# Row-max transpose jobs scheduled up to two jobs later, with their own semaphores and a doubled partial-max buffer

A Trainium2 kernel in raw Bass, reviewed for correctness before it was run.

## The reference

~~~python
import numpy as np
import jax
import jax.numpy as jnp
def _softmax(x, axis=-1):
    return jax.nn.softmax(x, axis=axis)
def _gelu(x):
    return jax.nn.gelu(x, approximate=True)
def _silu(x):
    return jax.nn.silu(x)
def _sigmoid(x):
    return jax.nn.sigmoid(x)
def _layernorm(x, axis=-1, eps=1e-05):
    m = jnp.mean(x, axis=axis, keepdims=True)
    v = jnp.var(x, axis=axis, keepdims=True)
    return (x - m) / jnp.sqrt(v + eps)
def _scatter_add(tgt, idx, src, axis=0):
    return tgt.at[idx].add(src)
def _segment_sum(src, seg, n):
    return jax.ops.segment_sum(src, seg, n)
kernel_name = 'mk_conv_preact_d2_conv_nhwc768_r4_5d087d'
def setup_inputs(seed: int=0):
    np.random.seed(seed)
    _w = jnp.asarray
    def _rec_inputs():
        import jax
        import jax.numpy as jnp
        _gk = jax.random.key(seed)
        x = -0.0004039 + 1 * jax.random.normal(jax.random.fold_in(_gk, 1), (16, 32, 32, 192), jnp.float32)
        return x
    x = _rec_inputs()
    def _L0_conv_setup():
        import jax, jax.numpy as jnp
        import numpy as np
        NUM_HEADS = 12
        DIM = 192
        HEAD_DIM = DIM // NUM_HEADS
        SCALE = HEAD_DIM ** (-0.5)
        H, W = (32, 32)
        B = 16
        def get_rel_pos(q_size, k_size, rel_pos):
            q_coords = jnp.arange(q_size)[:, None] * max(k_size / q_size, 1.0)
            k_coords = jnp.arange(k_size)[None, :] * max(q_size / k_size, 1.0)
            rel = q_coords - k_coords + (k_size - 1) * max(q_size / k_size, 1.0)
            return rel_pos[rel.astype(jnp.int32)]
        key = jax.random.key(seed)
        ks = jax.random.split(key, 6)
        x = jax.random.normal(ks[0], (B, H, W, DIM), jnp.float32)
        w_qkv = jax.random.normal(ks[1], (3 * DIM, DIM), jnp.float32) * 0.02
        b_qkv = jnp.zeros((3 * DIM,), jnp.float32)
        w_proj = jax.random.normal(ks[2], (DIM, DIM), jnp.float32) * 0.02
        b_proj = jnp.zeros((DIM,), jnp.float32)
        rel_pos_h = jax.random.normal(ks[3], (2 * H - 1, HEAD_DIM), jnp.float32) * 0.02
        rel_pos_w = jax.random.normal(ks[4], (2 * W - 1, HEAD_DIM), jnp.float32) * 0.02
        return {'x': x, 'w_qkv': w_qkv, 'b_qkv': b_qkv, 'w_proj': w_proj, 'b_proj': b_proj, 'rel_pos_h': rel_pos_h, 'rel_pos_w': rel_pos_w}
    _L0_conv_all = _L0_conv_setup()
    _L0_conv_in = {k: v for k, v in _L0_conv_all.items() if k in ('w_qkv', 'b_qkv', 'w_proj', 'b_proj', 'rel_pos_h', 'rel_pos_w')}
    del _L0_conv_all
    def _L1_conv_setup():
        import jax, jax.numpy as jnp
        import numpy as np
        D_MODEL = 192
        D_HEAD = 16
        N_HEADS = D_MODEL // D_HEAD
        KERNEL = 7
        NEG_INF = -1e+30
        def make_neighbourhood_mask(kernel_h, kernel_w, canvas_h, canvas_w):
            h_ramp = jnp.arange(canvas_h)
            w_ramp = jnp.arange(canvas_w)
            h_pos, w_pos = jnp.meshgrid(h_ramp, w_ramp, indexing='ij')
            start_h = jnp.clip(h_pos - kernel_h // 2, 0, canvas_h - kernel_h)[..., None, None]
            end_h = start_h + kernel_h
            start_w = jnp.clip(w_pos - kernel_w // 2, 0, canvas_w - kernel_w)[..., None, None]
            end_w = start_w + kernel_w
            h_range = h_ramp.reshape(1, 1, canvas_h, 1)
            w_range = w_ramp.reshape(1, 1, 1, canvas_w)
            mask = (h_range >= start_h) & (h_range < end_h) & (w_range >= start_w) & (w_range < end_w)
            return mask.reshape(canvas_h * canvas_w, canvas_h * canvas_w)
        key = jax.random.key(seed)
        k1, k2, k3, k4, k5, k6 = jax.random.split(key, 6)
        x = jax.random.normal(k1, (2, 48, 48, D_MODEL), dtype=jnp.float32)
        registers = jax.random.normal(k2, (16, D_MODEL), dtype=jnp.float32)
        scale = 1.0 / np.sqrt(D_MODEL)
        qkv_w = jax.random.normal(k3, (3 * D_MODEL, D_MODEL), dtype=jnp.float32) * scale
        qkv_b = jax.random.normal(k4, (3 * D_MODEL,), dtype=jnp.float32) * 0.01
        out_w = jax.random.normal(k5, (D_MODEL, D_MODEL), dtype=jnp.float32) * scale
        out_b = jax.random.normal(k6, (D_MODEL,), dtype=jnp.float32) * 0.01
        return {'x': x, 'registers': registers, 'qkv_w': qkv_w, 'qkv_b': qkv_b, 'out_w': out_w, 'out_b': out_b}
    _L1_conv_all = _L1_conv_setup()
    _L1_conv_in = {k: v for k, v in _L1_conv_all.items() if k in ('registers', 'qkv_w', 'qkv_b', 'out_w', 'out_b')}
    del _L1_conv_all
    return {'x': x, 'L0_conv_w_qkv': _L0_conv_in['w_qkv'], 'L0_conv_b_qkv': _L0_conv_in['b_qkv'], 'L0_conv_w_proj': _L0_conv_in['w_proj'], 'L0_conv_b_proj': _L0_conv_in['b_proj'], 'L0_conv_rel_pos_h': _L0_conv_in['rel_pos_h'], 'L0_conv_rel_pos_w': _L0_conv_in['rel_pos_w'], 'L1_conv_registers': _L1_conv_in['registers'], 'L1_conv_qkv_w': _L1_conv_in['qkv_w'], 'L1_conv_qkv_b': _L1_conv_in['qkv_b'], 'L1_conv_out_w': _L1_conv_in['out_w'], 'L1_conv_out_b': _L1_conv_in['out_b']}
def reference(x, L0_conv_w_qkv, L0_conv_b_qkv, L0_conv_w_proj, L0_conv_b_proj, L0_conv_rel_pos_h, L0_conv_rel_pos_w, L1_conv_registers, L1_conv_qkv_w, L1_conv_qkv_b, L1_conv_out_w, L1_conv_out_b):
    import jax
    import jax.numpy as jnp
    def _L0_conv_ref(x, w_qkv, b_qkv, w_proj, b_proj, rel_pos_h, rel_pos_w):
        import jax, jax.numpy as jnp
        import numpy as np
        NUM_HEADS = 12
        DIM = 192
        HEAD_DIM = DIM // NUM_HEADS
        SCALE = HEAD_DIM ** (-0.5)
        H, W = (32, 32)
        B = 16
        def get_rel_pos(q_size, k_size, rel_pos):
            q_coords = jnp.arange(q_size)[:, None] * max(k_size / q_size, 1.0)
            k_coords = jnp.arange(k_size)[None, :] * max(q_size / k_size, 1.0)
            rel = q_coords - k_coords + (k_size - 1) * max(q_size / k_size, 1.0)
            return rel_pos[rel.astype(jnp.int32)]
        Bx = x.shape[0]
        S = H * W
        qkv = (x @ w_qkv.T + b_qkv).reshape(Bx, S, 3, NUM_HEADS, HEAD_DIM)
        qkv = jnp.transpose(qkv, (2, 0, 3, 1, 4)).reshape(3, Bx * NUM_HEADS, S, HEAD_DIM)
        q, k, v = (qkv[0], qkv[1], qkv[2])
        Rh = get_rel_pos(H, H, rel_pos_h)
        Rw = get_rel_pos(W, W, rel_pos_w)
        r_q = q.reshape(Bx * NUM_HEADS, H, W, HEAD_DIM)
        rel_h = jnp.einsum('bhwc,hkc->bhwk', r_q, Rh)
        rel_w = jnp.einsum('bhwc,wkc->bhwk', r_q, Rw)
        attn_bias = (rel_h[:, :, :, :, None] + rel_w[:, :, :, None, :]).reshape(Bx * NUM_HEADS, S, S)
        scores = q @ jnp.swapaxes(k, -1, -2) * SCALE + attn_bias
        attn = jax.nn.softmax(scores, axis=-1)
        out = attn @ v
        out = out.reshape(Bx, NUM_HEADS, H, W, HEAD_DIM)
        out = jnp.transpose(out, (0, 2, 3, 1, 4)).reshape(Bx, H, W, DIM)
        return out @ w_proj.T + b_proj
    def _L1_conv_ref(x, registers, qkv_w, qkv_b, out_w, out_b):
        import jax, jax.numpy as jnp
        import numpy as np
        D_MODEL = 192
        D_HEAD = 16
        N_HEADS = D_MODEL // D_HEAD
        KERNEL = 7
        NEG_INF = -1e+30
        def make_neighbourhood_mask(kernel_h, kernel_w, canvas_h, canvas_w):
            h_ramp = jnp.arange(canvas_h)
            w_ramp = jnp.arange(canvas_w)
            h_pos, w_pos = jnp.meshgrid(h_ramp, w_ramp, indexing='ij')
            start_h = jnp.clip(h_pos - kernel_h // 2, 0, canvas_h - kernel_h)[..., None, None]
            end_h = start_h + kernel_h
            start_w = jnp.clip(w_pos - kernel_w // 2, 0, canvas_w - kernel_w)[..., None, None]
            end_w = start_w + kernel_w
            h_range = h_ramp.reshape(1, 1, canvas_h, 1)
            w_range = w_ramp.reshape(1, 1, 1, canvas_w)
            mask = (h_range >= start_h) & (h_range < end_h) & (w_range >= start_w) & (w_range < end_w)
            return mask.reshape(canvas_h * canvas_w, canvas_h * canvas_w)
        n, h, w, _ = x.shape
        nh, e = (N_HEADS, D_HEAD)
        s = h * w
        r = registers.shape[0]
        qkv = x @ qkv_w.T + qkv_b
        qkv = qkv.reshape(n, h, w, 3, nh, e)
        qkv = qkv.transpose(3, 0, 4, 1, 2, 5).reshape(3, n, nh, s, e)
        q, k, v = (qkv[0], qkv[1], qkv[2])
        reg_kv = registers @ qkv_w[D_MODEL:].T + qkv_b[D_MODEL:]
        reg_kv = reg_kv.reshape(r, 2, nh, e).transpose(1, 2, 0, 3)
        reg_k = jnp.broadcast_to(reg_kv[0][None], (n, nh, r, e))
        reg_v = jnp.broadcast_to(reg_kv[1][None], (n, nh, r, e))
        k_cat = jnp.concatenate([k, reg_k], axis=-2)
        v_cat = jnp.concatenate([v, reg_v], axis=-2)
        mask = make_neighbourhood_mask(KERNEL, KERNEL, h, w)
        mask_cat = jnp.concatenate([mask, jnp.ones((s, r), dtype=bool)], axis=-1)
        scale = 1.0 / jnp.sqrt(jnp.asarray(e, dtype=x.dtype))
        scores = jnp.einsum('bnqe,bnke->bnqk', q, k_cat) * scale
        scores = jnp.where(mask_cat[None, None], scores, NEG_INF)
        attn = jax.nn.softmax(scores, axis=-1)
        o = jnp.einsum('bnqk,bnke->bnqe', attn, v_cat)
        o = o.transpose(0, 2, 1, 3).reshape(n, h, w, nh * e)
        return o @ out_w.T + out_b
    def _gn(v, G=32, eps=1e-05):
        B_, H_, W_, C_ = v.shape
        g = v.reshape(B_, H_, W_, G, C_ // G)
        m = jnp.mean(g, axis=(1, 2, 4), keepdims=True)
        s = jnp.var(g, axis=(1, 2, 4), keepdims=True)
        return ((g - m) / jnp.sqrt(s + eps)).reshape(v.shape)
    def _ln_c(v, eps=1e-06):
        m = jnp.mean(v, axis=-1, keepdims=True)
        s = jnp.var(v, axis=-1, keepdims=True)
        return (v - m) / jnp.sqrt(s + eps)
    def _ln_t(v, eps=1e-05):
        m = jnp.mean(v, axis=-1, keepdims=True)
        s = jnp.var(v, axis=-1, keepdims=True)
        return (v - m) / jnp.sqrt(s + eps)
    def _to_tokens(v):
        B_, H_, W_, C_ = v.shape
        return v.reshape(B_, H_ * W_, C_)
    def _from_tokens(t, like):
        return t.reshape(like.shape)
    x = x + _L0_conv_ref(_gn(x), L0_conv_w_qkv, L0_conv_b_qkv, L0_conv_w_proj, L0_conv_b_proj, L0_conv_rel_pos_h, L0_conv_rel_pos_w)
    x = x + _L1_conv_ref(_gn(x), L1_conv_registers, L1_conv_qkv_w, L1_conv_qkv_b, L1_conv_out_w, L1_conv_out_b)
    return x
_drawn_inputs = setup_inputs
def setup_inputs(seed=0):
    import zlib
    import numpy as np
    out = dict(_drawn_inputs(seed))
    spreads = {'L0_conv_b_qkv': (0.0, 0.1), 'L0_conv_b_proj': (0.0, 0.1)}
    factors = {'L0_conv_w_qkv': 8.0,
     'L0_conv_rel_pos_h': 8.0,
     'L0_conv_rel_pos_w': 8.0,
     'L1_conv_qkv_b': 5.846,
     'L1_conv_out_b': 5.48}
    for name, (base, spread) in spreads.items():
        noise = np.random.default_rng([zlib.crc32(name.encode()), seed]).standard_normal(out[name].shape)
        drawn = base * np.exp(spread * noise) if base else spread * noise
        out[name] = jnp.asarray(drawn.astype(out[name].dtype))
    for name, factor in factors.items():
        out[name] = (out[name] * factor).astype(out[name].dtype)
    return out
~~~

## The kernel before

This version passed the check below.

Parts that the change does not touch are left out, as marked.

~~~python
import concourse.bass as bass
from concourse import mybir
from contextlib import ExitStack
B, H, W, C = 16, 32, 32, 192
S = H * W
NH, D = 12, 16
G, GH = 3, 4
TT = S // 128
CH = C // 2
REG = 16
KW = S + 32
WIN = 7
EPS = 1e-5
BIG = 60000.0
ROWS_MAX = (96, 112)
ROWS = 113
GC = GH * D
CG = C // 32
RELS = 4
QD, VAR, SLOTS = S // 4, 4, 3
PHASES = (2 * G, G)
UNITS = (2 * G * TT, G * (TT + 1))
STEPS = (UNITS[0] * 2, G * (2 + TT * GH))
ITEMS = (GH * 4 * 2, GH * TT)
HALF_UNITS = (6, 9)
SCORES, JOBS = (4, 3), 3
JOB_BANKS = ((4, 5, 7), (3, 4, 5))
TAIL = 3
RING = 2
def is_image(image, n):
    return isinstance(image, int) and image == n
def start_row(q):
    return min(max(q - WIN // 2, 0), H - WIN)
def key_rows(qt):
    return start_row(4 * qt), start_row(4 * qt + 3) + WIN
def query_rows(kt):
    seen = [q for q in range(H) if start_row(q) <= 4 * kt + 3 and start_row(q) + WIN > 4 * kt]
    return seen[0], seen[-1] + 1
def max_jobs(layer, image, part):
    return [("max", layer, image, part, n) for n in range(ITEMS[layer] + 1)]
def rel_jobs(image, g):
    return [("rel", 0, image, g, n) for n in range(RELS)]
def stat_jobs(layer, image):
    return [("stat", layer, image, 0, n) for n in range(2)]
MOVES = ("fill", "ask")
def fill(image, phase):
    return "fill", 0, image, phase, 0
def ask(image, phase):
    return "ask", 0, image, phase, 0
def cost(job):
    return {"rel": 4, "stat": 1, "max": (7, 5)[job[1]]}[job[0]]
def evenly(jobs, first, end):
    total, at, placed = sum(cost(job) for job in jobs), 0, []
    for job in jobs:
        placed.append((first + at * (end - first) // total, job))
        at += cost(job)
    return placed
def plan(steps, placed):
    after, jobs = [[] for _ in range(steps)], []
    for place, job in sorted(placed, key=lambda p: p[0]):
        if job[0] in MOVES:
            after[place].append((0, job, None))
            continue
        before = jobs[len(jobs) - JOBS] if len(jobs) >= JOBS else None
        after[place].append((len(jobs), job, before))
        jobs.append(job)
    return after
def in_turn(*jobs):
    return plan(len(jobs), list(enumerate(jobs)))
def last_job(after):
    jobs = [job for entries in after for _, job, _ in entries if job[0] not in MOVES]
    return jobs[-1] if jobs else None
def plan_l0(image, i1, n0):
    if is_image(image, 0):
        placed = evenly(max_jobs(0, image, 1), 0, 13) + evenly(max_jobs(0, image, 2), 13, 28)
    else:
        placed = evenly(max_jobs(0, image, 2), 0, 20)
    placed += evenly(max_jobs(0, image, 3), 27, 45) + evenly(max_jobs(0, image, 4), 45, 61)
    placed += evenly(max_jobs(0, image, 5), 61, 77)
    placed += [(8 + n, job) for n, job in enumerate(rel_jobs(image, 2))]
    placed += [(16 * p - 33, ask(image, p)) for p in (3, 4, 5)] + [(16 * p - 32, fill(image, p)) for p in (3, 4, 5)]
    if i1 is not None:
        placed += evenly(max_jobs(1, i1, 0), 13, 32) + evenly(max_jobs(1, i1, 1), 77, 94)
    if n0 is not None:
        placed += [(40 + 10 * n, job) for n, job in enumerate(stat_jobs(0, n0))]
    return plan(STEPS[0], placed)
def plan_l1(image, i0, n0):
    last = [(65 + 5 * n, job) for n, job in enumerate(stat_jobs(1, i0) if i0 is not None else [])]
    if n0 is None:
        placed = evenly(max_jobs(1, image, 2), 34 if i0 is None else 5, 62)
        return plan(STEPS[1], placed + last + (evenly(max_jobs(1, image, 1), 0, 28) if i0 is None else []))
    placed = evenly(max_jobs(1, image, 2), 0, 25)
    placed += [(2 + n, job) for n, job in enumerate(rel_jobs(n0, 0))]
    placed += [(0, ask(n0, 0)), (5, fill(n0, 0)), (6, ask(n0, 1)), (6, fill(n0, 1))]
    placed += [(24 + n, job) for n, job in enumerate(rel_jobs(n0, 1))]
    placed += [(28, ask(n0, 2)), (28, fill(n0, 2))]
    placed += evenly(max_jobs(0, n0, 0) + max_jobs(0, n0, 1), 25, STEPS[1] - TAIL)
    return plan(STEPS[1], placed + last)
def first_phases(image, *more):
    first = max_jobs(0, image, 0)
    return in_turn(*[ask(image, p) for p in range(SLOTS)], *rel_jobs(image, 0), fill(image, 0), fill(image, 1),
                   *first[:20], *rel_jobs(image, 1), fill(image, 2), *first[20:], *more)
def block_stages(i0, i1, n0):
    if i1 is not None:
        yield "prep", 1, i1, []
    if i0 is not None:
        if n0 is not None:
            yield "stats", 0, n0, []
        yield "main", 0, i0, plan_l0(i0, i1, n0)
        yield "out", 0, i0, []
    else:
        yield "jobs", 1, i1, in_turn(*max_jobs(1, i1, 0))
    if n0 is not None:
        yield "prep", 0, n0, []
    if i0 is not None:
        yield "stats", 1, i0, []
    if i1 is not None:
        yield "main", 1, i1, plan_l1(i1, i0, n0)
        yield "out", 1, i1, []
# ... lines 120 to 130 left out
def attention_kernel(nc, x, wqkv0, bqkv0, wo0, bo0, relh, relw, regs, wqkv1, bqkv1, wo1, bo1, out):
    F32, F16 = mybir.dt.float32, mybir.dt.float16
    ALU, ACT, AX = mybir.AluOpType, mybir.ActivationFunctionType, mybir.AxisListType
    WQKV, BQKV, WO, BO = (wqkv0, wqkv1), (bqkv0, bqkv1), (wo0, wo1), (bo0, bo1)
# ... lines 135 to 137 left out
    with ctx:
        def sb(name, shape, dt=F32):
            return ctx.enter_context(nc.sbuf_tensor(name, shape, dt))
        def sem(name):
            return ctx.enter_context(nc.semaphore(name))
        def sems(name):
            return [sem(f"{name}_l0"), sem(f"{name}_l1")]
        AR = sb("AR", [128, SLOTS, VAR, 2, GH, QD], F16)
        K0 = sb("K0", [128, NH, S], F16)
        A1, K1 = sb("A1", [128, NH, S], F16), sb("K1", [128, NH, KW], F16)
        queries = nc.dram_tensor("queries", (G, 2, D, 4, GH, QD), F16).ap()
        biases = nc.dram_tensor("biases", (G, 2, 32, 2, 4, GH, QD), F16).ap()
        mid = nc.dram_tensor("mid", (B, 128, TT, C), F32).ap()
        V = [sb(f"V{n}", [128, TT, NH, D + 1]) for n in range(2)]
# ... lines 152 to 157 left out
        oraw = sb("oraw", [128, G, S])
        flat = oraw[:].rearrange("p g n -> p (g n)")
        HI = flat[:, 0:G * S // 2].bitcast(F16).rearrange("p (g n) -> p g n", g=G)
        LO = flat[:, G * S // 2:G * S].bitcast(F16).rearrange("p (g n) -> p g n", g=G)
        WT = [sb(f"WT{n}", [CH + 1, 2, 3 * C]) for n in range(2)]
        WOT = [sb(f"WOT{n}", [CH + 1, 2, C]) for n in range(2)]
        ident = sb("ident", [128, 128])
        gmat = sb("gmat", [CH, CH])
        Z = sb("Z", [128, 2, 2, 48, 4], F16)
        QA = sb("QA", [128, 2, GH, QD], F16)
        relhi, rello = (xn[:, n, :].bitcast(F16).rearrange("p (k h q) -> p k h q", k=2, h=GH) for n in range(2))
        xsum = sb("xsum", [128, 2, C])
        xsq = sb("xsq", [128, C])
        onecol = sb("onecol", [128, 1])
        st = sb("st", [CH, 2, 2])
        gs = sb("gs", [CH, 2, 2])
        nrm = sb("nrm", [CH, 4, 2])
        epsc = sb("epsc", [CH, 2])
        negh = sb("negh", [CH, 2])
        scratch = sb("scratch", [CH, 5])
        negone = sb("negone", [CH, 2])
        mx = sb("mx", [128, ITEMS[0] // 2, 2])
        mxc = [sb("mxc0", [128, ITEMS[0] // 2]), sb("mxc1", [128, ITEMS[1]])]
        mrow = [sb("mrow0", [ITEMS[0] // 2, SLOTS, 128], F16), sb("mrow1", [ITEMS[1], G, 128], F16)]
        rcp = sb("rcp", [128, 2, 4, NH])
        wnat = flat[0:GC, 0:9 * C].rearrange("p (m c) -> p m c", m=9)
        wonat = flat[0:GC, 9 * C:12 * C].rearrange("p (m c) -> p m c", m=3)
        rtab = flat[0:63, 12 * C:12 * C + 256].rearrange("p (k c) -> p k c", k=2)
        rnat = flat[:, 12 * C + 256:13 * C + 256]
        flip = flat[0:63, 14 * C + 64:14 * C + 127]
        oneh = probs[0:32, 0, :, :].bitcast(F16).rearrange("p m n -> p (m n)").rearrange("p (m n) -> p m n", m=4)
        mask = probs[0:32, 1, :, :].bitcast(F16).rearrange("p m n -> p (m n)").rearrange("p (m n) -> p m n", m=4)
        ones = xres[0:1, :, :].bitcast(F16).rearrange("p t c -> p (t c)")[:, 0:KW]
        rhi = xres[0:GC, 4, 0:48].bitcast(F16).rearrange("p (g n) -> p g n", g=G)
        regT = xres[0:CH + 1, 6:8, 0:128]
        rlo = xres[0:GC, 5, 0:48].bitcast(F16).rearrange("p (g n) -> p g n", g=G)
        ktmp = xres[:, 4, 64:128].bitcast(F16).rearrange("p (k n) -> p k n", k=2)
        P = ctx.enter_context(nc.psum_tensor("P", [128, 8, 512], F32))
        def banks(a, n, rows=128):
            return P[0:rows, a:a + n, :].rearrange("p b n -> p (b n)")
        xin_in, xres_in = sem("xin_in"), sem("xres_in")
        pool_steps = sems("pool_steps")
        stat_done = sems("stat_done")
        stat_used = sems("stat_used")
        nb_done = sems("nb_done")
        xT_done = sems("xT_done")
        xn_act, xn_dve = sems("xn_act"), sems("xn_dve")
        qk_done = sems("qk_done")
        hi_done, lo_done = sems("hi_done"), sems("lo_done")
        v_done = sems("v_done")
        vc_done = sems("vc_done")
        q_in = [sem(f"q_in_set{k}") for k in range(2)]
        k_in = [[sem(f"k_in_l{m}_set{k}") for k in range(2)] for m in range(2)]
        rel_done, relhi_done, rello_done = sem("rel_done"), sem("relhi_done"), sem("rello_done")
        queries_out = [sem(f"queries_out{g}") for g in range(G)]
        biases_out = [sem(f"biases_out{g}") for g in range(G)]
        qa_in = [sem(f"qa_in{g}") for g in range(G)]
        ar_in = [sem(f"ar_in{p}") for p in range(PHASES[0])]
        ones_done, ones_again = sems("ones_done"), sem("ones_again")
        mid_out, mid_in = sem("mid_out"), sem("mid_in")
        smax_done = sems("smax_done")
        smax_used = sems("smax_used")
        comb_done = sem("comb_done")
        mrow_in = [[sem(f"mrow_in{p}_l{n}") for p in range(PHASES[n])] for n in range(2)]
        st_done = sems("st_done")
        p_done = sems("p_done")
        pv_done = sems("pv_done")
        o_done = sems("o_done")
        ot_done = sems("ot_done")
        rcp_done = sems("rcp_done")
        on_done = sems("on_done")
        ob_done = sems("ob_done")
        obc_done = sems("obc_done")
        y_done = sems("y_done")
        res_done = sems("res_done")
        out_in = sem("out_in")
        PER_ITEMS = [PHASES[n] * (ITEMS[n] + 1) for n in range(2)]
        PER_Q, PER_K, PER_QA, PER_AR = 12 * 16, 12 * 16, 4 * 16, 6 * 16
        PER_QUERIES, PER_BIASES = 8 * 16, 4 * 16
        PER_MROW = (VAR * 16, 16)
        SUM_STEPS, POOL_STEPS = 3 * TT - 2, 3 * TT - 2 + 5
        ROWS_IN, KEYS_IN = (4 + NH - 1 + 12) * 16, 4 * 16
        w_in = sems("w_in")
        tab_in = sem("tab_in")
        scratch_zero = sem("scratch_zero")
        consts_done = sem("consts_done")
        rows_done = sem("rows_done")
        rows_in, keys_in = sem("rows_in"), sem("keys_in")
        onehot_done = sem("onehot_done")
        tr_done = sem("tr_done")
        wt_done = sem("wt_done")
        kb_done = sem("kb_done")
        tab_done = sem("tab_done")
        tabhi_done = sem("tabhi_done")
        regT_done = sem("regT_done")
        reg_done = sem("reg_done")
        reghi_done = sem("reghi_done")
        regkv_done = sem("regkv_done")
        dve_set = sem("dve_set")
        pool_chain = sem("pool_chain")
        block = ctx.enter_context(nc.Block())
        def qk_cols(t, k):
            return t[:, 0:2 * C].rearrange("p (g k c) -> p g k c", g=G, k=2)[:, :, k, :]
        def run_stages(eng, stage):
            for s in before_loop():
                stage(*s)
            with eng.Fori(1, B - 1) as i:
                for s in block_stages(i, i - 1, i + 1):
                    stage(*s)
            for s in after_loop():
                stage(*s)
        def consumed(job):
            kind, layer, image, part, n = job
            if kind == "rel":
                return rello_done, (image * G + part) * RELS + n + 1
            if kind == "stat":
                return stat_used[layer], image * 2 + n + 1
            return smax_used[layer], image * PER_ITEMS[layer] + part * (ITEMS[layer] + 1) + n + 1
        def rel_view(bank, n, operand):
            table, part = n // 2, 8 * (n % 2)
            t = operand[:, table, :, :].rearrange("p h (l w) -> p h l w", w=16)
            if table == 0:
                return bank.rearrange("p (l h w) -> p h l w", l=8, h=GH), t[:, :, part:part + 8, :]
            return bank.rearrange("p (w h l) -> p h l w", w=8, h=GH), t[:, :, :, part:part + 8]
        def rows_to_operands(queue, L, im, part, copies, done, take_wait=None):
            def wait(ready, groups):
                queue.wait_ge(ready[L], im * G + groups)
                if take_wait:
                    take_wait((hi_done, lo_done).index(ready) + (0 if groups == 1 else 2))
            for k, (lo, hi) in enumerate(((0, 1), (1, G))):
                for n, (dst, r, src) in enumerate(copies):
                    if n == 0:
                        wait(hi_done, hi)
                    elif src is LO and copies[n - 1][2] is HI:
                        wait(lo_done, hi)
                    for j in range(GH):
                        row = part * GC + D * j
                        queue.dma_start(dst[r:r + D, GH * lo + j:GH * hi:GH, 0:S],
                                        src[row:row + D, lo:hi, :]).then_inc(done[k], 16)
        def blocked(t):
            return t.rearrange("p (v l w) -> p l v w", v=2, w=16)
# ... lines 299 to 301 left out
        def _(sp):
            sp.dma_start(xin[:], x_t[0]).then_inc(xin_in, 16)
            for n in range(2):
# ... lines 305 to 314 left out
                if n == 0:
                    for k, t in enumerate((relh, relw)):
                        for copy in range(8):
                            sp.dma_start(rtab[:, k, copy * D:(copy + 1) * D], t).then_inc(tab_in, 16)
# ... lines 319 to 344 left out
            def biases_away(im, g):
                for s, (t, ready) in enumerate(((relhi, relhi_done), (rello, rello_done))):
                    sp.wait_ge(ready, (im * G + g + 1) * RELS)
                    for table in range(2):
                        sp.dma_start(biases[g, table, :, s].rearrange("k a h n -> k a (h n)"),
                                     t[:, table, :, :]).then_inc(biases_out[g], 16)
            def fill_slot(im, p):
                g, half = p // 2, p % 2
                if p >= SLOTS:
                    sp.wait_ge(st_done[0], im * STEPS[0] + (p - SLOTS + 1) * STEPS[0] // PHASES[0])
                else:
                    sp.wait_ge(biases_out[g], (im + 1) * PER_BIASES)
# ... lines 357 to 363 left out
            def operands_out(im):
                for g in range(G):
                    if g == 1:
                        query_blocks(im, 0)
                    if g == 1 and is_image(im, 0):
                        static_keys()
                    for s, (t, ready) in enumerate(((HI, hi_done), (LO, lo_done))):
                        sp.wait_ge(ready[0], im * G + g + 1)
                        for j in range(GH):
# ... lines 373 to 375 left out
            def moves(job):
                what, layer, image, part, n = job
                if what == "fill":
                    fill_slot(image, part)
# ... lines 380 to 437 left out
        def _(pool):
# ... lines 439 to 464 left out
            def static_rows():
# ... lines 466 to 477 left out
                R = WIN // 2
# ... lines 479 to 547 left out
        def _(act):
# ... lines 549 to 574 left out
            def stage(kind, L, im, after):
# ... lines 576 to 596 left out
                if kind == "main" and L == 0:
                    for step in range(STEPS[0]):
# ... lines 599 to 605 left out
                        high_parts(after[step], L)
                        if j and u and u % TT == 0:
                            phase_out(im, u // TT - 1)
                    phase_out(im, PHASES[0] - 1)
                if kind == "main" and L == 1:
                    step = 0
                    for g in range(G):
                        for u in range(TT + 1):
# ... lines 614 to 623 left out
                            if u == HALF_UNITS[0] + 1:
                                local_out(im, g, 0)
                            if u == 0 and g:
                                local_out(im, g - 1, 1)
                    local_out(im, G - 1, 1)
# ... lines 629 to 633 left out
            def high_parts(entries, L):
                for at, job, _ in entries:
                    if job[0] == "ask":
                        ask_queries(job[2], job[3])
                    if job[0] == "rel":
                        act.wait_ge(rel_done, consumed(job)[1])
                        src, dst = rel_view(P[:, JOB_BANKS[L][at % JOBS], :], job[4], relhi)
                        copy(dst, src).then_inc(relhi_done, 1)
            def ask_queries(im, p):
# ... lines 643 to 661 left out
        def _(dve):
            V_ = nc.vector
            V_.memset(xn[CH:CH + 1, :, :], 1.0)
            V_.memset(P[:, 6:8, :], 0.0)
            V_.memset(K0[96:97, :, :], 1.0)
            V_.memset(K1[0:64, :, S:KW], 0.0)
            V_.memset(K1[64:112, :, S:KW], 0.0)
            for n in range(2):
                V_.memset(V[n][:, :, :, D:D + 1], 1.0)
            V_.memset(Z[:], 0.0)
            V_.memset(vreg[:], 0.0).then_inc(dve_set, 1)
            dve.wait_ge(dve_set, 1)
            for j in range(GH):
                V_.memset(vreg[32 * j:32 * j + REG, :, 32 * j + D:32 * j + D + 1], 1.0).then_inc(dve_set, 1)
            dve.wait_ge(tab_done, 1)
            for k in range(2):
                V_.tensor_copy(ktmp[:, k, 0:63], P[:, 4 + k, 0:63]).then_inc(tabhi_done, 1)
            dve.wait_ge(tabhi_done, 2)
            for a in range(4):
                r = slice(32 * a, 32 * a + 32)
                for k, second in ((0, a // 2), (1, a % 2)):
                    y = slice(16 - 16 * second, 63 - 16 * second)
                    V_.tensor_copy(Z[r, k, 0, 0:47, a], P[r, 4 + k, y])
                    V_.tensor_tensor(Z[r, k, 1, 0:47, a], P[r, 4 + k, y], ktmp[r, k, y], ALU.subtract)
            V_.tensor_copy(regT[0:CH, :, :], P[0:CH, 4:6, 128:256]).then_inc(regT_done, 1)
            dve.wait_ge(reg_done, 1)
            V_.tensor_copy(rhi, P[0:GC, 0:G, 0:32]).then_inc(reghi_done, 1)
            dve.wait_ge(reghi_done, 1)
            V_.tensor_tensor(rlo, P[0:GC, 0:G, 0:32], rhi, ALU.subtract)
            for j in range(GH):
                r = slice(32 * j, 32 * j + 32)
                last = V_.tensor_copy(vreg[r, :, 32 * j:32 * j + D],
                                      P[r, 3, 0:C].rearrange("p (g c) -> p g c", g=G)[:, :, D * j:D * j + D])
            last.then_inc(regkv_done, 1)
            def low_parts(entries, L):
                for at, job, _ in entries:
                    what, layer, image, part, n = job
                    used, value = consumed(job)
                    bank = P[:, JOB_BANKS[L][at % JOBS], :]
                    if what == "rel":
                        dve.wait_ge(relhi_done, value)
                        (src, high), (_, low) = rel_view(bank, n, relhi), rel_view(bank, n, rello)
                        V_.tensor_tensor(low, src, high, ALU.subtract).then_inc(used, 1)
                    if what == "stat":
                        dve.wait_ge(stat_done[layer], value)
                        V_.tensor_copy((st, gs)[n][:].rearrange("p a b -> p (a b)"),
                                       bank[0:CH, 0:4]).then_inc(used, 1)
                    if what == "max":
                        dve.wait_ge(smax_done[layer], value)
                        if n == ITEMS[layer]:
                            slot = part % SLOTS if layer == 0 else part
                            rows_ = ITEMS[0] // 2 if layer == 0 else ITEMS[1]
                            V_.tensor_scalar(mrow[layer][:, slot, :], bank[0:rows_, 0:128], -1.0, None,
                                             ALU.mult).then_inc(used, 1)
                        elif layer == 0:
                            V_.reduce_max(mx[:, n // 2, n % 2:n % 2 + 1], bank, AX.X).then_inc(used, 1)
                            if n == ITEMS[0] - 1:
                                dve.wait_ge(used, value)
                                V_.tensor_reduce(mxc[0][:], mx[:], AX.X, ALU.max).then_inc(comb_done, 1)
                        else:
                            lo, hi = key_rows(n % TT)
                            V_.reduce_max(mxc[1][:, n:n + 1], bank[:, 0:W * (hi - lo) + REG],
                                          AX.X).then_inc(used, 1)
            def stage(kind, L, im, after):
                if kind == "prep":
                    dve.wait_ge(nb_done[L], im + 1)
                    for half in range(2):
                        dve.wait_ge(xT_done[L], im * 4 + 2 * half + 2)
                        dst, src = xn[0:CH, 1, 512 * half:512 * half + 512], P[0:CH, 2 + half, :]
                        if L == 0:
                            dst, src = blocked(dst), as_image(src)
                        V_.tensor_scalar(dst, src, nrm[:, 2, 1:2], nrm[:, 3, 1:2],
                                         ALU.mult, ALU.add).then_inc(xn_dve[L], 1)
                    for m, b in enumerate((6, 4, 0)):
                        dve.wait_ge(hi_done[L], im * G + m + 1)
                        V_.tensor_tensor(LO[:, m, :], banks(b, 2), HI[:, m, :],
                                         ALU.subtract).then_inc(lo_done[L], 1)
                for entries in after:
                    low_parts(entries, L)
                if kind == "out":
                    dve.wait_ge(pv_done[L], im * UNITS[L] + UNITS[L])
                    for q in range(2):
                        dve.wait_ge(ot_done[L], im * TT + 4 * q + 4)
                        src = P[:, 4 * q:4 * q + 4, 0:NH * 32].rearrange("p t (h r) -> p t h r", r=32)
                        V_.reciprocal(rcp[:, q, :, :], src[:, :, :, D]).then_inc(rcp_done[L], 1)
                        dve.wait_ge(rcp_done[L], im * 2 + q + 1)
                        V_.tensor_tensor(onorm[:, 4 * q:4 * q + 4, :].rearrange("p t (h d) -> p t h d", h=NH),
                                         src[:, :, :, 0:D],
                                         rcp[:, q, :, :].unsqueeze(3).broadcast_to((128, 4, NH, D)),
                                         ALU.mult).then_inc(on_done[L], 1)
                    acc = xres if L == 0 else xin
                    if L == 0:
                        dve.wait_ge(xres_in, im * 16 + 16)
                    else:
                        dve.wait_ge(mid_in, im * 16 + 16)
                    for b in range(4):
                        dve.wait_ge(y_done[L], im * 4 + b + 1)
                        y = P[:, 4 + b, 0:2 * C].rearrange("p (t c) -> p t c", t=2)
                        V_.tensor_tensor(acc[:, 2 * b:2 * b + 2, :], y, acc[:, 2 * b:2 * b + 2, :],
                                         ALU.add).then_inc(res_done[L], 1)
            run_stages(dve, stage)
        @block.tensor
        def _(pe):
# ... lines 765 to 787 left out
            for g in range(G):
                chunks(P[0:GC, g, 0:32], lambda k, s: qk_cols(WT[1][0:k, s, :], 1)[:, g, :],
                       lambda k, s: regT[0:k, s, 0:32])
            chunks(P[:, 3, 0:C], lambda k, s: regT[0:k, s, :],
                   lambda k, s: WT[1][0:k, s, 2 * C:3 * C]).then_inc(reg_done, 1)
            pe.wait_ge(regkv_done, 1)
            def project(L, im):
# ... lines 795 to 805 left out
                y_read()
                if L == 1 and not is_image(im, 0):
                    pe.wait_ge(res_done[1], im * 4)
                for m, b in enumerate((6, 4, 0)):
                    for half in range(2):
                        if m == 0:
                            pe.wait_ge(xn_act[L], im * 2 + half + 1)
                            pe.wait_ge(xn_dve[L], im * 2 + half + 1)
                        last = chunks(P[:, b + half, :], lambda k, s: WT[L][0:k, s, 128 * m:128 * m + 128],
                                      lambda k, s: xn[0:k, s, half * 512:(half + 1) * 512])
                    last.then_inc(qk_done[L], 1)
                for n, b in enumerate((2, 3, 6, 7)):
                    if n == 2:
                        pe.wait_ge(lo_done[L], im * G + 1)
                    for t in (2 * n, 2 * n + 1):
                        last = chunks(P[:, b, (t % 2) * C:(t % 2 + 1) * C],
                                      lambda k, s: xn[0:k, s, 128 * t:128 * t + 128],
                                      lambda k, s: WT[L][0:k, s, 2 * C:3 * C])
                    last.then_inc(v_done[L], 1)
                unread_qkv.append((L, im))
            unread_y, unread_qkv, again = [], [], [0]
            def y_read():
                while unread_y:
                    yl, yi = unread_y.pop()
                    pe.wait_ge(res_done[yl], yi * 4 + 4)
            def banks_read(k):
# ... lines 832 to 838 left out
            def run_job(bank, job, before):
                what, layer, image, part, n = job
                if before:
                    pe.wait_ge(*consumed(before))
                if what == "stat":
                    if n == 0:
                        pe.wait_ge(pool_steps[layer], image * POOL_STEPS + SUM_STEPS)
                        for c in range(2):
                            for k in range(2):
                                last = mm(bank[0:CH, 2 * c + k:2 * c + k + 1], xsum[:, k, c * CH:(c + 1) * CH],
                                          onecol[:], start=True, stop=True)
                    else:
                        pe.wait_ge(*consumed(job[:4] + (0,)))
                        last = mm(bank[0:CH, 0:4], gmat[:], st[:].rearrange("p a b -> p (a b)"),
                                  start=True, stop=True)
                    last.then_inc(stat_done[layer], 1)
                    return
                if what == "rel":
# ... lines 857 to 862 left out
                    for b in range(8):
                        line = 8 * (n % 2) + b
                        rhs = q[:, :, :, line] if table else q[:, :, line, :]
                        for s in range(2):
                            lhs = Z[:, table, s, 15 - line:47 - line, :].rearrange("p x a -> p (x a)")
                            last = mm(bank[:, 64 * b:64 * b + 64], lhs, rhs, start=(s == 0), stop=(s == 1))
                    last.then_inc(rel_done, 1)
                    return
                if n == 0 and layer == 0:
                    if part in (0, 2):
                        pe.wait_ge(k_in[0][part // 2], (image + 1) * PER_K)
                    if is_image(image, 0):
                        pe.wait_ge(keys_in, KEYS_IN)
                    pe.wait_ge(ar_in[part], (image + 1) * PER_AR)
                if n == 0 and layer == 1 and part < 2:
                    pe.wait_ge(q_in[part], (image + 1) * PER_Q)
                    pe.wait_ge(k_in[1][part], (image + 1) * PER_K)
                if n == ITEMS[layer]:
                    if layer == 0:
                        pe.wait_ge(comb_done, image * PHASES[0] + part + 1)
                        last = nc.tensor.transpose(bank[0:ITEMS[0] // 2, 0:128], mxc[0][:], ident[:])
                    else:
                        pe.wait_ge(*consumed(job[:4] + (n - 1,)))
                        last = nc.tensor.transpose(bank[0:ITEMS[1], 0:128], mxc[1][:], ident[:])
                elif layer == 0:
                    c, j, q, half = n // 16, n // 4 % 4, n // 2 % 2, n % 2
                    h = GH * (part // 2) + j
                    for v in (2 * half, 2 * half + 1):
                        last = mm(bank[:, QD * (v % 2):QD * (v % 2) + QD],
                                  AR[0:ROWS_MAX[0], part % SLOTS, v, c, j, 128 * q:128 * q + 128],
                                  K0[0:ROWS_MAX[0], h, QD * v:QD * v + QD], start=True, stop=True)
                else:
                    h, qt = GH * part + n // TT, n % TT
                    lo, hi = key_rows(qt)
                    cols = W * (hi - lo)
                    lhs = A1[0:ROWS_MAX[1], h, 128 * qt:128 * qt + 128]
                    mm(bank[:, 0:cols], lhs, K1[0:ROWS_MAX[1], h, W * lo:W * hi], start=True, stop=True)
                    last = mm(bank[:, cols:cols + REG], lhs, K1[0:ROWS_MAX[1], h, S:S + REG], start=True, stop=True)
                last.then_inc(smax_done[layer], 1)
            def run_jobs(entries, L):
                for at, job, before in entries:
                    if job[0] not in MOVES:
                        banks_read(2)
                        run_job(P[:, JOB_BANKS[L][at % JOBS], :], job, before)
            def jobs_read(after):
                job = last_job(after)
                if job:
                    pe.wait_ge(*consumed(job))
            def attend_global(im, after):
                y_read()
                if is_image(im, 0):
                    pe.wait_ge(rows_in, ROWS_IN)
                    pe.wait_ge(out_in, 16)
                def use(u):
                    p, kt = u // TT, u % TT
                    pe.wait_ge(p_done[0], im * STEPS[0] + 2 * u + 2)
                    if u == 0:
                        banks_read(2)
                    elif kt == 0:
                        pe.wait_ge(o_done[0], im * PHASES[0] + p)
                    for j in range(GH):
                        last = mm(P[32 * j:32 * j + D + 1, 6, :], V[0][:, kt, GH * (p // 2) + j, :],
# ... lines 925 to 948 left out
            def attend_local(im, after):
                y_read()
                ends, step = [], 0
                def use(full):
# ... lines 953 to 963 left out
                    else:
                        lo, hi = (W * r for r in query_rows(u - 1))
                        for half in range(2):
                            a, b = max(lo, 512 * half), min(hi, 512 * half + 512)
                            for j in range(GH if a < b else 0):
                                last = mm(P[32 * j:32 * j + D + 1, 6 + half, a - 512 * half:b - 512 * half],
# ... lines 970 to 972 left out
                for full in range(UNITS[1]):
# ... lines 974 to 976 left out
                    for j in range(GH if u else 2):
                        if step >= SCORES[1]:
                            pe.wait_ge(p_done[1], im * STEPS[1] + step - SCORES[1] + 1)
                        if step < 2:
                            banks_read(step)
                        bank, h = P[:, step % SCORES[1], :], GH * g + j
                        if u == 0:
                            for jj in range(GH):
                                last = mm(bank[32 * jj:32 * jj + 32, :], K1[0:ROWS, GH * g + jj, S:KW],
                                          A1[0:ROWS, GH * g + jj, 512 * j:512 * j + 512], start=True, stop=True)
                        else:
                            lo, hi = (W * r for r in query_rows(u - 1))
                            last = mm(bank[:, 0:hi - lo], K1[0:ROWS, h, 128 * (u - 1):128 * u],
                                      A1[0:ROWS, h, lo:hi], start=True, stop=True)
                        last.then_inc(st_done[1], 1)
# ... lines 992 to 998 left out
            def deliver(L, im):
                for t in range(TT):
# ... lines 1001 to 1005 left out
                    last.then_inc(ot_done[L], 1)
                if L == 0 or not (isinstance(im, int) and im + 2 >= B):
                    pe.wait_ge(ones_done[L], im + 1)
                for q in range(2):
# ... lines 1010 to 1044 left out
_INS = ["x", "L0_conv_w_qkv", "L0_conv_b_qkv", "L0_conv_w_proj", "L0_conv_b_proj", "L0_conv_rel_pos_h",
        "L0_conv_rel_pos_w", "L1_conv_registers", "L1_conv_qkv_w", "L1_conv_qkv_b", "L1_conv_out_w",
        "L1_conv_out_b"]
def kernel(**inputs):
# ... lines 1049 to 1054 left out
    for name in _INS:
        a = _np.ascontiguousarray(inputs[name])
        arrays[f"in_{name}_dram"] = a
        args.append(nc.dram_tensor(f"in_{name}_dram", a.shape, _mybir.dt.from_np(a.dtype), kind="ExternalInput").ap())
    out = nc.dram_tensor("out_0_dram", (B, H, W, C), _mybir.dt.float32, kind="ExternalOutput").ap()
# ... lines 1060 to 1063 left out
~~~

## The change

At the end of each phase, a job transposes the collected row maxima, and the tensor engine has to wait for the vector engine's last reductions before it can run. The change lets that job slip behind as many as two later jobs, so the tensor engine has work while the reductions finish. The transposes get their own `row_done` and `row_used` counters, because they no longer complete in line with the ordinary max items. `mx` gets two halves chosen by phase parity, so the next layer-0 phase can begin reducing before the previous transpose has been taken.

~~~diff
--- before.py
+++ after.py
@@ -54,11 +54,24 @@
     for job in jobs:
         placed.append((first + at * (end - first) // total, job))
         at += cost(job)
     return placed
+def is_row(job):
+    return job[0] == "max" and job[4] == ITEMS[job[1]]
+def rows_later(placed):
+    for at in [n for n, (_, job) in enumerate(placed) if is_row(job)][::-1]:
+        to, passed = at, 0
+        while passed < 2 and to + 1 < len(placed):
+            follower = placed[to + 1][1]
+            if placed[to + 1][0] > placed[at][0] + 2 or is_row(follower) or follower[1] == 1 and placed[at][1][1] == 1 and follower[0] == "max":
+                break
+            to, passed = to + 1, passed + (follower[0] not in MOVES)
+        row = placed.pop(at)
+        placed.insert(to, (placed[to - 1][0] if to > at else row[0], row[1]))
+    return placed
 def plan(steps, placed):
     after, jobs = [[] for _ in range(steps)], []
-    for place, job in sorted(placed, key=lambda p: p[0]):
+    for place, job in rows_later(sorted(placed, key=lambda p: p[0])):
         if job[0] in MOVES:
             after[place].append((0, job, None))
             continue
         before = jobs[len(jobs) - JOBS] if len(jobs) >= JOBS else None
@@ -175,9 +188,9 @@
         epsc = sb("epsc", [CH, 2])
         negh = sb("negh", [CH, 2])
         scratch = sb("scratch", [CH, 5])
         negone = sb("negone", [CH, 2])
-        mx = sb("mx", [128, ITEMS[0] // 2, 2])
+        mx = sb("mx", [128, 2, ITEMS[0] // 2, 2])
         mxc = [sb("mxc0", [128, ITEMS[0] // 2]), sb("mxc1", [128, ITEMS[1]])]
         mrow = [sb("mrow0", [ITEMS[0] // 2, SLOTS, 128], F16), sb("mrow1", [ITEMS[1], G, 128], F16)]
         rcp = sb("rcp", [128, 2, 4, NH])
         wnat = flat[0:GC, 0:9 * C].rearrange("p (m c) -> p m c", m=9)
@@ -214,10 +227,10 @@
         qa_in = [sem(f"qa_in{g}") for g in range(G)]
         ar_in = [sem(f"ar_in{p}") for p in range(PHASES[0])]
         ones_done, ones_again = sems("ones_done"), sem("ones_again")
         mid_out, mid_in = sem("mid_out"), sem("mid_in")
-        smax_done = sems("smax_done")
-        smax_used = sems("smax_used")
+        smax_done, row_done = sems("smax_done"), sems("row_done")
+        smax_used, row_used = sems("smax_used"), sems("row_used")
         comb_done = sem("comb_done")
         mrow_in = [[sem(f"mrow_in{p}_l{n}") for p in range(PHASES[n])] for n in range(2)]
         st_done = sems("st_done")
         p_done = sems("p_done")
@@ -230,9 +243,9 @@
         obc_done = sems("obc_done")
         y_done = sems("y_done")
         res_done = sems("res_done")
         out_in = sem("out_in")
-        PER_ITEMS = [PHASES[n] * (ITEMS[n] + 1) for n in range(2)]
+        PER_ITEMS = [PHASES[n] * ITEMS[n] for n in range(2)]
         PER_Q, PER_K, PER_QA, PER_AR = 12 * 16, 12 * 16, 4 * 16, 6 * 16
         PER_QUERIES, PER_BIASES = 8 * 16, 4 * 16
         PER_MROW = (VAR * 16, 16)
         SUM_STEPS, POOL_STEPS = 3 * TT - 2, 3 * TT - 2 + 5
@@ -271,9 +284,11 @@
             if kind == "rel":
                 return rello_done, (image * G + part) * RELS + n + 1
             if kind == "stat":
                 return stat_used[layer], image * 2 + n + 1
-            return smax_used[layer], image * PER_ITEMS[layer] + part * (ITEMS[layer] + 1) + n + 1
+            if is_row(job):
+                return row_used[layer], image * PHASES[layer] + part + 1
+            return smax_used[layer], image * PER_ITEMS[layer] + part * ITEMS[layer] + n + 1
         def rel_view(bank, n, operand):
             table, part = n // 2, 8 * (n % 2)
             t = operand[:, table, :, :].rearrange("p h (l w) -> p h l w", w=16)
             if table == 0:
@@ -706,19 +721,19 @@
                         dve.wait_ge(stat_done[layer], value)
                         V_.tensor_copy((st, gs)[n][:].rearrange("p a b -> p (a b)"),
                                        bank[0:CH, 0:4]).then_inc(used, 1)
                     if what == "max":
-                        dve.wait_ge(smax_done[layer], value)
+                        dve.wait_ge((row_done if is_row(job) else smax_done)[layer], value)
                         if n == ITEMS[layer]:
                             slot = part % SLOTS if layer == 0 else part
                             rows_ = ITEMS[0] // 2 if layer == 0 else ITEMS[1]
                             V_.tensor_scalar(mrow[layer][:, slot, :], bank[0:rows_, 0:128], -1.0, None,
                                              ALU.mult).then_inc(used, 1)
                         elif layer == 0:
-                            V_.reduce_max(mx[:, n // 2, n % 2:n % 2 + 1], bank, AX.X).then_inc(used, 1)
+                            V_.reduce_max(mx[:, part % 2, n // 2, n % 2:n % 2 + 1], bank, AX.X).then_inc(used, 1)
                             if n == ITEMS[0] - 1:
                                 dve.wait_ge(used, value)
-                                V_.tensor_reduce(mxc[0][:], mx[:], AX.X, ALU.max).then_inc(comb_done, 1)
+                                V_.tensor_reduce(mxc[0][:], mx[:, part % 2, :, :], AX.X, ALU.max).then_inc(comb_done, 1)
                         else:
                             lo, hi = key_rows(n % TT)
                             V_.reduce_max(mxc[1][:, n:n + 1], bank[:, 0:W * (hi - lo) + REG],
                                           AX.X).then_inc(used, 1)
@@ -897,9 +912,9 @@
                     cols = W * (hi - lo)
                     lhs = A1[0:ROWS_MAX[1], h, 128 * qt:128 * qt + 128]
                     mm(bank[:, 0:cols], lhs, K1[0:ROWS_MAX[1], h, W * lo:W * hi], start=True, stop=True)
                     last = mm(bank[:, cols:cols + REG], lhs, K1[0:ROWS_MAX[1], h, S:S + REG], start=True, stop=True)
-                last.then_inc(smax_done[layer], 1)
+                last.then_inc((row_done if is_row(job) else smax_done)[layer], 1)
             def run_jobs(entries, L):
                 for at, job, before in entries:
                     if job[0] not in MOVES:
                         banks_read(2)
~~~

## The check

The check is the build for the chip, then a run in the instruction-level simulator with its race detector on. The run must end, and the outputs must be finite and agree with the reference within bounds. The ways it can end:

A. it passes
B. a data race: two accesses to the same memory (SBUF, PSUM or DRAM) that nothing orders, a PSUM bank conflict among them
C. a semaphore race: a wait that different increments can meet, or an increment or clear that is not ordered with a wait and can change what the wait sees
D. deadlock or hang: instructions wait on each other for ever, whether the build finds the cycle, the simulator stops, or the run times out
E. NaN or inf turns up in an output or on the way
F. wrong values: finite, but they differ from the reference by more than the check allows
G. a read of memory that was never written or still holds another tile's data, or an access out of bounds
H. the build refuses the kernel: no space, an operand or instruction that the hardware rules do not allow, or a check of the builder such as low-precision accumulation
I. the chip stops the program with an error

## The review, before the run

**Plan order.** `rows_later` works from the last row to the first. It moves each row right and gives it the place of the follower it lands behind (`placed[to - 1][0]` after the pop). Places stay non-decreasing, so `after` and the index `at` agree. PE, ACT and DVE all take their bank from the same `at % JOBS`. No row passes another row, so both counters stay monotone.

**Deadlock by lateness.** A layer-0 row must precede the first step of its phase, at 16 steps per phase.
- Image 0: phase 1 goes from 12 to 13 (needed at 16). Phase 2 stays at place 27, behind two phase-3 items (needed at 32).
- Other images: phase 2 stays at 19, behind two layer-1 items.
- Phase 3 goes 44→45 (needed at 48), phase 4 goes 60→61 (64), and phase 5 goes 76→77 (80) where layer-1 items follow it.
- In `plan_l1`, the next image's phase 0 goes 60→62 behind one item, and its phase 1 stays at 97.
- Layer-1 phase 2 goes 24→25 behind two `rel` jobs (needed at 68).
- Layer-1 phase 0 goes 31→33 and passes `fill(4)`, which waits for 32 score steps. That row is needed only in the later layer-1 main stage, so no cycle forms.

A passed phase-3 or phase-4 item waits on `ar_in`. Its fill sits at place 16 or 32 and needs only 16 or 32 score steps, which are already issued. Phase 5's row passes layer-1 phase-1 items waiting on `q_in[1]`. Those items already stood before step 80, and their operands come from the earlier layer-1 `prep`.

**Counts.** `PER_ITEMS` is now 6·32 = 192 and 3·32 = 96. `smax_used` is indexed by `part * ITEMS[layer] + n + 1`, with rows excluded. PE increments `row_done` once per row, DVE increments `row_used` once per row, and both are compared with `image * PHASES[layer] + part + 1`. The layer-1 wait `consumed(job[:4] + (n - 1,))` gives item 31's count. `dve.wait_ge(used, value)` before the combine still names item 31.

**`mx`.** DVE may now run items 0 and 1 of phase p+1 before row p, but they write the other half. The same half returns at p+2. By then DVE has waited on `row_done` for p, and PE signalled that after `comb_done` for p. Six phases per image keep parity alternating across images.

**`mxc`.** `mxc[0]` is single. Its next write comes at item 31 of the next phase, while the row slips at most two jobs, so DVE has passed `row_done` first. For `mxc[1]`, any layer-1 item would overwrite a column. The condition `follower[1] == 1 and placed[at][1][1] == 1 and follower[0] == "max"` stops the row there.

**`mrow`.** Layer 0 reuses a slot three phases later. PE reaches that row only after the scores of the slot's previous phase, which needed the slot's DMA. Layer 1 reuses its slot in the next image.

**PSUM banks.** `before` is computed from the moved list, so each reuse waits on `consumed` of the job three earlier, row or item. `jobs_read` waits for the last job. DVE consumes in list order, and the kernel already relies on such ordering, for example one `dve_set` increment after many memsets.

**Shapes.** `mx[:, part % 2, :, :]` is [128, 16, 2] reduced to [128, 16]; the item target is [128, 1]. Values and dtypes are unchanged.

**Space.** `mx` grows from 128 to 256 bytes per partition. By the visible tensors, with guesses for the hidden ones, the total is near 211,000 bytes. The Trainium skill's SBUF page leaves about 208 KiB (212,992) on trn2. That is tight but fits. Four more semaphores are needed.

**Least trust.** The DMA that waits for a finished `mrow` is not shown. If it uses `consumed(job)`, it follows the change. If it spells out the old `smax_used` count, it would hang or read early. The helper's use elsewhere makes the first far likelier.

A 0.86, B 0.03, C 0.01, D 0.04, E 0.005, F 0.02, G 0.005, H 0.025, I 0.005

Forecast: A

## The result

The version passed the check. It also gave the right result on a Trainium2 chip.

## An earlier try

An earlier version of this change deadlocked:

~~~text
DeadlockException: Deadlock detected!
simulate(): machine quiescent with 17 timeline(s) still parked — deadlock:
  core 0 I-13926: parked on SemWait { wait: SyncWait { sync_type: semaphore, id: 172, ant_name: Some("mrow_in2_l1"), wait_mode: sem_ge_imm, wait_value: Some(240), wait_reg: None }, receive_overhead_ns: 12 }
  core 0 I-1426: parked on SemWait { wait: SyncWait { sync_type: semaphore, id: 107, ant_name: Some("stat_used_l1"), wait_mode: sem_ge_imm, wait_value: Some(32), wait_reg: None }, receive_overhead_ns: 35 }
  core 0 I-1428: parked on DeviceAcquire { device: Engine { engine: Pool, component: WAIT_STAGE }, role: OTHER, parts: DeviceParts { mask: 65535, mode: 0 } }
  core 0 I-1430: parked on DeviceAcquire { device: Engine { engine: Pool, component: WAIT_STAGE }, role: OTHER, parts: DeviceParts { mask: 65535, mode: 0 } }
  core 0 I-1432: parked on DeviceAcquire { device: Engine { engine: Pool, component: WAIT_STAGE }, role: OTHER, parts: DeviceParts { mask: 65535, mode: 0 } }
  core 0 I-1434: parked on DeviceAcquire { device: Engine { engine: Pool, component: WAIT_STAGE }, role: OTHER, parts: DeviceParts { mask: 65535, mode: 0 } }
[cut]
~~~

From that version to this one:

~~~diff
--- before.py
+++ after.py
@@ -56,19 +56,19 @@
         at += cost(job)
     return placed
 def is_row(job):
     return job[0] == "max" and job[4] == ITEMS[job[1]]
 def rows_later(placed):
     for at in [n for n, (_, job) in enumerate(placed) if is_row(job)][::-1]:
         to, passed = at, 0
         while passed < 2 and to + 1 < len(placed):
             follower = placed[to + 1][1]
-            if is_row(follower) or follower[1] == 1 and placed[at][1][1] == 1 and follower[0] == "max":
+            if placed[to + 1][0] > placed[at][0] + 2 or is_row(follower) or follower[1] == 1 and placed[at][1][1] == 1 and follower[0] == "max":
                 break
             to, passed = to + 1, passed + (follower[0] not in MOVES)
         row = placed.pop(at)
         placed.insert(to, (placed[to - 1][0] if to > at else row[0], row[1]))
     return placed
 def plan(steps, placed):
     after, jobs = [[] for _ in range(steps)], []
     for place, job in rows_later(sorted(placed, key=lambda p: p[0])):
         if job[0] in MOVES:
~~~

## Which parts matter

Each of these was run through the same check:

- the change without its part at lines 710 to 710 (from `dve.wait_ge(smax_done[layer], value)`) of the kernel before: failed with a data race ("PsumBankConflict: PSUM bank conflict (core 0): PE WRITE(P) and the earlier DVE READ(P) both use PSUM bank 5, partitions 0-31, and nothing orders them: the earlier instruction is DVE instruction #87 and engine PE is only synchronized with DVE instructions through #86. Two engines may not access one 2048-byte PSUM bank within the same 32-partition quadrant at the same time, reads included and whether or not their bytes overlap (here partitions 0-15 on DVE and 0-15 on PE): the bank is one single-ported RAM per partition and the hardware does not arbitrate. ")
- the change without its part at lines 717 to 901 (from `V_.reduce_max(mx[:, n // 2, n % 2:n % 2 + 1], bank, AX.X).then_inc(use`) of the kernel before: was refused by the build ("AssertionError: tensor_reduce output free size mismatch: expected 1 elements per partition for axis=X, but output has 2 elements. Input shape: (128, 512), output shape: (128, 1, 2) /   line 777, in _: run_stages(dve, stage) /   line 276, in run_stages: stage(*s)")

## Why

**How late a row may go.** This is the place that decides, and the earlier try shows it. That try lacked only `placed[to + 1][0] > placed[at][0] + 2`.

- Its deadlock report has a wait on `mrow_in2_l1` for 240. With `PER_MROW` 16 for layer 1, that is the fifteenth delivery, so image 14, phase 2. It also has a wait on `stat_used_l1` for 32, which is 15·2 + 2: the second `stat` job of image 15.
- Image 14 as layer 1 with image 15 as layer 0 and no `n0` is the drained block after the loop. There `plan_l1` spreads phase 2 with `evenly(max_jobs(1, image, 2), ... 5, 62)`. The row has 160 of 165 cost units before it, so its place is 5 + 160·57//165 = 60. Its only followers are the `stat` jobs at 65 and 70. Unbounded, the row took place 70.
- Layer 1 has 34 steps per group (2 + 8·4), so group 2 starts at step 68. In code order the group's scores, which read `A1[0:ROWS, ...]` with the extra max row, come before the transpose placed after step 70. The wait for the row's DMA therefore came ahead of the work that feeds it. The second `stat`, also at 70, was stuck behind the same point.
- Now 65 > 60 + 2 breaks the search and the row stays at 60.

The line holding the `mrow_in2_l1` wait is left out and the report is cut, so the engine that held that wait is inferred. In the loop trips, phase 2 moves only from 24 to 25 with or without the bound, which fits a failure that appears only in the drained block.

**Separate counters.** Once a row slips behind items of another phase, one `smax` count in the old order no longer names it. PE now raises `row_done`, DVE raises `row_used`, and both match `image * PHASES[layer] + part + 1`. The run without the DVE line at 710 shows that the wait must change with the number. DVE then waited on `smax_done` for the small row number, which earlier items had already met. It read the bank before the transpose, and the detector reported PE writing bank 5 against an earlier unordered DVE read, partitions 0-15 on both sides. Those are the 16 rows of `bank[0:ITEMS[0] // 2, 0:128]`.

**PSUM reuse.** `plan` computes `before` after `rows_later`, so the job three earlier is the one in the moved list. PE, ACT and DVE index `JOB_BANKS` by the same `at`. Had the move come after `before` was chosen, PE could wait on the wrong job. Not run.

**`mx`.** Items of the next phase write `part % 2` while the row of this phase is pending. The run that left out lines 717 to 901 was refused for output shape (128, 1, 2). It shows only that allocation and indexing must change together, not that two halves are needed. A single `mx` was not run.

**`mxc`.** `mxc[0]` is rewritten only after item 31 of the next phase. A row passes at most two jobs, so DVE has taken it by then. `mxc[1]` is written by every layer-1 item, and the `follower[1] == 1` clause stops a layer-1 row there. Dropping that clause was not run.

**Not settled.** The contents of `before_loop` and `after_loop`, and the DMA that waits for a finished `mrow`, are left out. The passing run covers them but does not explain them.

## On a chip

The result says this version also gave the right result on a Trainium2 chip, so its correctness there is shown for that run. Of the faults met on the way, the bank conflict matters there too: the PSUM page of the Trainium skill says colliding accesses to a bank are not arbitrated, raise an error status and can return wrong data, so the bank ordering is worth holding to on hardware. Whether the later rows save time on the chip is shown by nothing here.

## The review in hindsight

The forecast was right. What decided it was the numeric table of row places against the steps that need them, together with the matched `row_done`/`row_used` counts; the left-out-line run confirms the DVE wait on `row_done` in the second.

There is a real gap. For layer-1 phase 2 the table lists only "phase 2 goes 24→25 behind two `rel` jobs (needed at 68)", which is the loop's branch with `n0` present. The branch `if n0 is None` was not traced, and that is where the earlier try deadlocked: row at 60, followers at 65 and 70, need at 68. The review never named the `+ 2` bound as the term that makes the schedule safe. Both branches of `plan_l1` are printed, so the count could have been made before any run.

"Least trust" went to the unseen `mrow` DMA, while the place where the earlier try failed lay in visible code. The space total leaned on guesses for hidden tensors; the build settled it.

## What to carry to other kernels

When a scheduling pass moves a job later, compute its new place against the step that first needs its result, in every plan the kernel builds, with the drained blocks after the loop included. Sparse plans let a job jump far: a bound on jobs passed does not bound steps passed. When a reordered job leaves a shared counter for its own, change the signal, the wait and the number together, because a small number held against the old counter can be met at once and the read can then run ahead of the write.
